# A change to a kernel

A Trainium2 kernel in raw Bass. Each change is traced through the code before it is run; then its result is given, and at the end why.

## The inputs

From the reference program:

~~~python
kernel_name = 'mk_vit_tower_cls_d1_tok_img1024_r4_e984e3'
~~~

The reference program's inputs, by name, type and shape:

~~~text
x: float32 [32, 3, 96, 96]
cls_tok: float32 [1, 1, 256]
L0_tok_W: float32 [256, 768]
L0_tok_b: float32 [256]
L0_tok_class_token: float32 [1, 1, 256]
L0_tok_pos_embedding: float32 [1, 37, 256]
L0_attn_wq_lat: float32 [256, 64]
L0_attn_wk_lat: float32 [256, 64]
L0_attn_wv_lat: float32 [256, 64]
L0_attn_wq_heads: float32 [64, 256]
L0_attn_wk_heads: float32 [64, 256]
L0_attn_wv_heads: float32 [64, 256]
L0_attn_w_proj: float32 [256, 256]
L0_attn_b_proj: float32 [256]
L0_ffn_Win: float32 [256, 64]
L0_ffn_bin_: float32 [64]
L0_ffn_W1: float32 [64, 16]
L0_ffn_b1: float32 [64, 16]
L0_ffn_W2: float32 [64, 16]
L0_ffn_b2: float32 [64]
L0_ffn_Wout: float32 [64, 256]
L0_ffn_bout: float32 [256]
~~~

## The kernel

This version passes the check below. Parts that the changes do not touch are left out, as marked.

~~~python
from contextlib import ExitStack
import concourse.bass as bass
from concourse import mybir
F32 = mybir.dt.float32
BF16 = mybir.dt.bfloat16
ALU = mybir.AluOpType
ACT = mybir.ActivationFunctionType
AX_X = mybir.AxisListType.X
IMAGES = 32
PATCH = 16
GRID = 6
NP = GRID * GRID
T = NP + 2
D = 256
DC = D // 128
KIN = 3 * PATCH * PATCH
KC = KIN // 128
LAT = 64
HEADS = 16
HD = D // HEADS
STRIPS = HEADS // 2
ROWS = 4
M = 64
INNER = 16
KH = INNER // 2
QB = 4
NQ = IMAGES // QB
QT = QB * T
HALF = QT // 2
S3 = 3
CH = [(0, 3), (3, 3), (6, 2)]
VW = HD + 1
EPS = 1e-5
SCALE = float(HD) ** -0.5
SMALL = {"ident": 128, "causal": T, "parity": 2, "side": 2, "block": STRIPS, "tok_bias": DC, "cls2": 2 * DC,
         "pos0": DC, "pos": DC * NP, "bproj": DC, "bout": DC, "fbin": 1, "fw1": KH, "fb1": KH, "fw2": KH, "fb2": 1}
ATT_W = {"wlat": DC * 3 * LAT, "wqk_heads": D, "wv_heads": D}
FFN_W = {"wproj": DC * D, "win": DC * 2 * M, "wout": D}
def columns(fields, name):
    names = list(fields)
    start = sum(fields[n] for n in names[:names.index(name)])
    return slice(start, start + fields[name])
def build(nc, xT, wT, small_in, att_w_in, ffn_w_in, out):
    with ExitStack() as ctx:
        def sb(name, shape, dt=F32):
            return ctx.enter_context(nc.sbuf_tensor(name, shape, dt))
        def ps(name, shape):
            return ctx.enter_context(nc.psum_tensor(name, shape, F32))
        def sem(name):
            return ctx.enter_context(nc.semaphore(name))
        w_tok = sb("w_tok", [128, DC, KC, 128])
# ... lines 52 to 54 left out
        ident = small[:, columns(SMALL, "ident")]
        causal = small[0:HALF, columns(SMALL, "causal")]
        parity = small[:, columns(SMALL, "parity")]
        side = small[:, columns(SMALL, "side")]
        block = small[0:S3 * T, columns(SMALL, "block")]
        tok_bias = small[:, columns(SMALL, "tok_bias")]
        cls2 = small[:, columns(SMALL, "cls2")].rearrange("p (c n) -> p c n", c=DC)
        pos0 = small[:, columns(SMALL, "pos0")]
# ... lines 63 to 67 left out
        fw2, fb2 = small[:, columns(SMALL, "fw2")], small[:, columns(SMALL, "fb2")]
        wlat = att_w[:, columns(ATT_W, "wlat")].rearrange("p (c n) -> p c n", c=DC)
        wqk_heads = att_w[:, columns(ATT_W, "wqk_heads")]
        wvh = att_w[0:LAT, columns(ATT_W, "wv_heads")]
        wproj = ffn_w[:, columns(FFN_W, "wproj")].rearrange("p (c n) -> p c n", c=DC)
        win = ffn_w[:, columns(FFN_W, "win")].rearrange("p (c n) -> p c n", c=DC)
        wout = ffn_w[:, columns(FFN_W, "wout")]
        ident_bf = sb("ident_bf", [HALF, HALF], BF16)
        causal_bf = sb("causal_bf", [HALF, QB * 2, T], BF16)
        posb = sb("posb", [128, DC, NP])
        minus_half = sb("minus_half", [HALF, 2])
        warm = sb("warm", [1, 1])
        x_sb = sb("x_sb", [128, KC, QB * NP])
        hT = sb("hT", [128, DC, QB, T])
        h_bias = sb("h_bias", [128, NQ, DC, QT])
        st1 = sb("st1", [HALF, 2, 6])
        mv1 = sb("mv1", [HALF, 2, 2])
        ve1 = sb("ve1", [HALF, 2])
        rstd1 = sb("rstd1", [HALF, 2])
        xn = sb("xn", [HALF, 2, D])
        xnT = sb("xnT", [128, DC, QT])
        lat_qk = sb("lat_qk", [128, QT])
        lat_v = sb("lat_v", [LAT, QB, S3, T])
        Qm = sb("Qm", [128, DC, QB, 2, T])
        Kz = sb("Kz", [128, DC, QB, 2, T])
# ... lines 93 to 95 left out
        P = sb("P", [HALF, QB, STRIPS, T])
        PT = sb("PT", [S3 * T, QB, len(CH), 2 * T])
# ... lines 98 to 110 left out
        hidw = sb("hidw", [128, KH + 1, QT])
        g = sb("g", [128, QT])
        o = sb("o", [128, DC, QT])
        bank = ps("bank", [128, 8, 512])
        scores = bank[0:HALF, 0:ROWS, 0:QB * 2 * T].rearrange("p r (n k) -> p r n k", k=T)
        hT_ps = bank[:, 4, 0:DC * QB * NP].rearrange("p (c n) -> p c n", c=DC)
        xn2T_ps = bank[:, 5, 0:DC * QT].rearrange("p (c n) -> p c n", c=DC)
        PT_ps = [bank[0:S3 * T, i, 0:2 * len(CH) * 2 * T].rearrange("p (b j n) -> p b j n", b=2, j=len(CH))
                 for i in range(2)]
        h_ps = bank[0:HALF, 2, :].rearrange("p (t d) -> p t d", t=2)
        s_ps = bank[:, 3, 0:QT]
        y_ps = [bank[0:64 + T, 4 + t, 0:STRIPS * 2 * VW].rearrange("p (s a v) -> p s a v", s=STRIPS, a=2)
                for t in range(2)]
        v_ps = [bank[0:S3 * T, 6 + i, :].rearrange("p (b d) -> p b d", b=2) for i in range(2)]
        yT_ps = [bank[:, u, 0:DC * 2 * T].rearrange("p (c t n) -> p c t n", c=DC, t=2) for u in range(2)]
        xnT_ps = bank[:, 3, 0:DC * QT].rearrange("p (c n) -> p c n", c=DC)
        q_ps = bank[:, 4, 0:DC * QT]
        k_ps = bank[:, 5, 0:DC * QT]
        o_ps = bank[:, 2, 0:DC * QT].rearrange("p (c n) -> p c n", c=DC)
        proj_ps = bank[:, 6, 0:DC * QT].rearrange("p (c n) -> p c n", c=DC)
        lqk_ps = bank[:, 7, 0:QT]
        lv_ps = bank[0:LAT, 7, QT:2 * QT].rearrange("p (b t) -> p b t", b=QB)
        h2_ps = bank[0:HALF, 5, :].rearrange("p (t d) -> p t d", t=2)
        w_tok_in, small_in_sem, att_w_sem, ffn_w_sem = (
            sem("w_tok_in"), sem("small_in_sem"), sem("att_w_sem"), sem("ffn_w_sem"))
        warm_done = sem("warm_done")
        x_in = sem("x_in")
        psum_clear, set_dve, set_pool = sem("psum_clear"), sem("set_dve"), sem("set_pool")
        hT_done, hT_kept = sem("hT_done"), sem("hT_kept")
        h_done = sem("h_done")
        st1_done, mv1_done, ve1_done, rstd1_done, xn_made = (
            sem("st1_done"), sem("mv1_done"), sem("ve1_done"), sem("rstd1_done"), sem("xn_made"))
        xnT_done, xnT_kept = sem("xnT_done"), sem("xnT_kept")
        lat_done, lat_kept = sem("lat_done"), sem("lat_kept")
        V_done, V_copied, V_kept = sem("V_done"), sem("V_copied"), sem("V_kept")
        Q_done, Q_kept = sem("Q_done"), sem("Q_kept")
        K_done, K_kept = sem("K_done"), sem("K_kept")
# ... lines 148 to 152 left out
        h_bias_made, h2_bias_made = sem("h_bias_made"), sem("h2_bias_made")
        st2_done, mv2_done, ve2_done, rstd2_done, xn2_made = (
            sem("st2_done"), sem("mv2_done"), sem("ve2_done"), sem("rstd2_done"), sem("xn2_made"))
        xn2T_done, xn2T_kept = sem("xn2T_done"), sem("xn2T_kept")
        s_done, s_kept = sem("s_done"), sem("s_kept")
        hid_made = sem("hid_made")
        hidw_made, g_made = sem("hidw_made"), sem("g_made")
        o_done, o_made, o_out = sem("o_done"), sem("o_made"), sem("o_out")
        x_v = xT.rearrange("q p n -> q p n")
        SET_DVE = 1 + DC + 2 * QB + 3
        blk = ctx.enter_context(nc.Block())
        def again(n):
            return not isinstance(n, int) or n >= 1
        def steps(eng, step):
            step(0, lambda n: 0 <= n < NQ)
            step(1, lambda n: 0 <= n < NQ)
            with eng.Fori(2, NQ - 2) as q:
                step(q, lambda n: True)
            step(NQ - 2, lambda n: 0 <= n < NQ)
            step(NQ - 1, lambda n: 0 <= n < NQ)
        @blk.sync
        def _(sp):
            sp.dma_start(x_sb[:].rearrange("p k n -> p (k n)"), x_v[0]).then_inc(x_in, 16)
            sp.dma_start(small[:], small_in).then_inc(small_in_sem, 16)
            sp.dma_start(w_tok[:, 1], wT[1]).then_inc(w_tok_in, 16)
            sp.dma_start(ffn_w[:], ffn_w_in).then_inc(ffn_w_sem, 16)
            sp.sem_inc(o_out, 16)
            def load(q):
                sp.wait_ge(hT_done, q)
                sp.dma_start(x_sb[:].rearrange("p k n -> p (k n)"),
                             x_v[bass.ds(q, 1)].rearrange("a p n -> (a p) n")).then_inc(x_in, 16)
            def store(q):
                sp.wait_ge(o_made, q + 1)
                sp.dma_start(out[bass.ds(q, 1)].rearrange("a p n -> (a p) n"),
                             o[:].rearrange("p c n -> p (c n)")).then_inc(o_out, 16)
            def step(q, have):
                if have(q + 2):
                    load(q + 2)
                if have(q - 2):
                    store(q - 2)
            load(1)
            steps(sp, step)
            store(NQ - 2)
            store(NQ - 1)
            sp.wait_ge(o_out, 16 * (NQ + 1))
        @blk.gpsimd
        def _(pool):
            pool.memset(minus_half[:], -0.5).then_inc(set_pool, 1)
            pool.memset(Vbd[:], 0.0).then_inc(set_pool, 1)
            pool.wait_ge(set_pool, 2)
            pool.wait_ge(small_in_sem, 16)
            for b in range(QB):
                pool.tensor_copy(Vbd[:, b, :, :, HD], block.unsqueeze(2).to_broadcast([S3 * T, STRIPS, 2]))\
                    .then_inc(set_pool, 1)
            def rstd(ve, r, ready, done, n):
                pool.wait_ge(ready, n + 1)
                pool.tensor_tensor(r[:], ve[:], minus_half[:], ALU.pow).then_inc(done, 1)
            def weigh_hidden(q, part):
                rows = slice(part * KH // 2, (part + 1) * KH // 2)
                pool.wait_ge(hid_made, 2 * q + part + 1)
                if again(q) and part == 0:
                    pool.wait_ge(g_made, q)
                pool.tensor_tensor(hidw[:, rows, :], hid[:, rows, :],
                                   fw2[:, rows].unsqueeze(2).to_broadcast([128, KH // 2, QT]), ALU.mult).then_inc(hidw_made, 1)
            def spread_v(q, first_quad=False):
                if not first_quad:
                    pool.wait_ge(y_done, 2 * q)
                for i in range(2):
                    pool.wait_ge(V_copied, 2 * q + i + 1)
                    for b in (2 * i, 2 * i + 1):
                        last = pool.tensor_tensor(
                            Vbd[:, b, :, :, 0:HD], Vc[:, b, :].rearrange("p (s a d) -> p s a d", s=STRIPS, a=2),
                            block.unsqueeze(2).unsqueeze(3).to_broadcast([S3 * T, STRIPS, 2, HD]), ALU.mult)
                last.then_inc(V_kept, 1)
            def add_bproj(q):
                pool.wait_ge(hT_kept, q + 1)
                pool.tensor_tensor(h_bias[:, bass.ds(q, 1), :, :].rearrange("p a c n -> p (a c) n"),
                                   hT[:].rearrange("p c b t -> p c (b t)"),
                                   bproj.unsqueeze(2).to_broadcast([128, DC, QT]), ALU.add).then_inc(h_bias_made, 1)
            def add_bout(q):
                pool.wait_ge(h2T_made, q + 1)
                pool.tensor_tensor(h2_bias[:, bass.ds(q, 1), :, :].rearrange("p a c n -> p (a c) n"), h2T[:],
                                   boutb.unsqueeze(2).to_broadcast([128, DC, QT]), ALU.add).then_inc(h2_bias_made, 1)
            def norm1(q):
                rstd(ve1, rstd1, ve1_done, rstd1_done, q)
                add_bproj(q)
            norm1(0)
            spread_v(0, first_quad=True)
            norm1(1)
            def step(q, have):
                if have(q + 2):
                    norm1(q + 2)
                if have(q - 1):
                    weigh_hidden(q - 1, 0)
                if have(q + 1):
                    spread_v(q + 1)
                rstd(ve2, rstd2, ve2_done, rstd2_done, q)
                add_bout(q)
                if have(q - 1):
                    weigh_hidden(q - 1, 1)
            steps(pool, step)
            weigh_hidden(NQ - 1, 0)
            weigh_hidden(NQ - 1, 1)
        @blk.scalar
        def _(act):
            act.dma_start(w_tok[:, 0], wT[0]).then_inc(w_tok_in, 16)
            act.dma_start(att_w[:], att_w_in).then_inc(att_w_sem, 16)
            act.wait_ge(set_pool, 1)
            act.activation(warm[:], minus_half[0:1, 0:1], ACT.Exp).then_inc(warm_done, 1)
            act.wait_ge(small_in_sem, 16)
            def keep_xnT(q):
                act.wait_ge(xnT_done, q + 1)
                act.activation(xnT[:], xnT_ps, ACT.Copy).then_inc(xnT_kept, 1)
            def keep_lat(q):
                act.wait_ge(lat_done, q + 1)
                if again(q):
                    act.wait_ge(K_done, q)
                    act.wait_ge(V_done, 2 * q)
                act.activation(lat_qk[:], lqk_ps, ACT.Copy).then_inc(lat_kept, 1)
                act.activation(lat_v[:], lv_ps.unsqueeze(2).to_broadcast([LAT, QB, S3, T]), ACT.Copy).then_inc(lat_kept, 1)
            def copy_v(q):
                if again(q):
                    act.wait_ge(V_kept, q)
                for i in range(2):
                    act.wait_ge(V_done, 2 * q + i + 1)
                    act.activation(Vc[:, 2 * i:2 * i + 2, :], v_ps[i], ACT.Copy).then_inc(V_copied, 1)
            def keep_qk(q):
                act.wait_ge(Q_done, q + 1)
                if again(q):
                    act.wait_ge(S_done, ROWS * q)
                for a in range(2):
                    act.activation(Qm[:, :, :, a, :].rearrange("p c b t -> p (c b) t"),
                                   q_ps.rearrange("p (n t) -> p n t", t=T), ACT.Copy,
                                   scale=parity[:, a:a + 1]).then_inc(Q_kept, 1)
                act.wait_ge(K_done, q + 1)
                for a in range(2):
                    act.activation(Kz[:, :, :, a, :].rearrange("p c b t -> p (c b) t"),
                                   k_ps.rearrange("p (n t) -> p n t", t=T), ACT.Copy,
                                   scale=side[:, a:a + 1]).then_inc(K_kept, 1)
            def exponentials(q):
                for r in range(ROWS):
                    act.wait_ge(sub_done, ROWS * q + r + 1)
                    Pr = P[:, :, 2 * r:2 * r + 2, :]
                    act.activation(Pr, Pr, ACT.Exp, scale=SCALE).then_inc(exp_done, 1)
            def keep_PT(q):
                if again(q):
                    act.wait_ge(y_done, 2 * q)
                for i in range(2):
                    act.wait_ge(PT_done, 2 * q + i + 1)
                    act.activation(PT[:, 2 * i:2 * i + 2, :, :], PT_ps[i], ACT.Copy).then_inc(PT_kept, 1)
            def keep_yT(q):
                act.wait_ge(yT_done, q + 1)
                for u in range(2):
                    act.activation(yT[:].rearrange("p c (t u) n -> p c t u n", u=2)[:, :, :, u, :],
                                   yT_ps[u], ACT.Copy).then_inc(yT_kept, 1)
            def keep_xn2T(q):
                act.wait_ge(xn2T_done, q + 1)
                act.activation(xn2T[:], xn2T_ps, ACT.Copy).then_inc(xn2T_kept, 1)
            def keep_s(q):
                act.wait_ge(s_done, q + 1)
                act.activation(s[:], s_ps, ACT.Identity, bias=fbin[:, 0:1]).then_inc(s_kept, 1)
            def hidden(q, part):
                if part == 0:
                    act.wait_ge(s_kept, q + 1)
                    if again(q):
                        act.wait_ge(hidw_made, 2 * q)
                for k in range(part * KH // 2, (part + 1) * KH // 2):
                    last = act.activation(hid[:, k, :], s[:], ACT.Relu, bias=fb1[:, k:k + 1], scale=fw1[:, k:k + 1])
                last.then_inc(hid_made, 1)
            keep_xnT(0)
            keep_lat(0)
            keep_qk(0)
            copy_v(0)
            keep_xnT(1)
            keep_lat(1)
            def step(q, have):
                exponentials(q)
                keep_PT(q)
                if have(q - 1):
                    keep_xn2T(q - 1)
                    keep_s(q - 1)
                    hidden(q - 1, 0)
                if have(q + 1):
                    copy_v(q + 1)
                keep_yT(q)
                if have(q + 2):
                    keep_xnT(q + 2)
                if have(q + 1):
                    keep_qk(q + 1)
                if have(q - 1):
                    hidden(q - 1, 1)
                if have(q + 2):
                    keep_lat(q + 2)
            steps(act, step)
            keep_xn2T(NQ - 1)
            keep_s(NQ - 1)
            hidden(NQ - 1, 0)
            hidden(NQ - 1, 1)
        @blk.vector
        def _(dve):
            dve.memset(bank[:, 4:6, :], 0.0).then_inc(psum_clear, 1)
            dve.memset(bank[:, 0:2, :], 0.0).then_inc(psum_clear, 1)
            dve.memset(rsum[:], 1.0).then_inc(set_dve, 1)
            dve.wait_ge(small_in_sem, 16)
            for c in range(DC):
                dve.tensor_scalar(posb[:, c, :], pos[:, c, :], tok_bias[:, c:c + 1], None, ALU.add).then_inc(set_dve, 1)
            for b in range(QB):
                dve.tensor_copy(hT[:, :, b, 0], cls2[:, :, 0]).then_inc(set_dve, 1)
                dve.tensor_tensor(hT[:, :, b, 1], cls2[:, :, 1], pos0, ALU.add).then_inc(set_dve, 1)
            dve.tensor_copy(ident_bf[:], ident[0:HALF, 0:HALF]).then_inc(set_dve, 1)
            dve.tensor_copy(causal_bf[:], causal.unsqueeze(1).to_broadcast([HALF, QB * 2, T])).then_inc(set_dve, 1)
            dve.tensor_copy(hidw[:, KH, :], fb2.to_broadcast([128, QT])).then_inc(set_dve, 1)
            dve.wait_ge(set_dve, SET_DVE)
            def keep_hT(q):
                dve.wait_ge(hT_done, q + 1)
                if again(q):
                    dve.wait_ge(h_done, q)
                    dve.wait_ge(h_bias_made, q)
                dve.tensor_tensor(hT[:, 0, :, 2:T],
                                  hT_ps[:, 0, :].rearrange("p (b n) -> p b n", b=QB),
                                  posb[:, 0, :].unsqueeze(1).to_broadcast([128, QB, NP]), ALU.add)
                dve.tensor_tensor(hT[:, 1, :, 2:T],
                                  hT_ps[:, 1, :].rearrange("p (b n) -> p b n", b=QB),
                                  posb[:, 1, :].unsqueeze(1).to_broadcast([128, QB, NP]), ALU.add).then_inc(hT_kept, 1)
            def stats(src, st, mv, ve, st_done, mv_done, ve_done, n, ready):
                dve.wait_ge(ready, n + 1)
                for t in range(2):
                    dve.bn_stats(st[:, t, :], src[:, t, :]).then_inc(st_done, 1)
                dve.wait_ge(st_done, 2 * n + 2)
                dve.nop(nofuse=True)
                for t in range(2):
                    dve.bn_aggr(mv[:, t, :], st[:, t, :]).then_inc(mv_done, 1)
                dve.wait_ge(mv_done, 2 * n + 2)
                dve.tensor_scalar(ve[:], mv[:, :, 1], EPS, None, ALU.add).then_inc(ve_done, 1)
            def normalize(src, mv, r, dst, r_done, made, n, free):
                dve.wait_ge(r_done, n + 1)
                if again(n):
                    dve.wait_ge(free, n)
                for t in range(2):
                    dve.tensor_scalar(dst[:, t, :], src[:, t, :], mv[:, t, 0:1], r[:, t:t + 1],
                                      ALU.subtract, ALU.mult).then_inc(made, 1)
            def stats1(q):
                stats(h_ps, st1, mv1, ve1, st1_done, mv1_done, ve1_done, q, h_done)
            def normalize1(q):
                normalize(h_ps, mv1, rstd1, xn, rstd1_done, xn_made, q, xnT_done)
            def stats2(q):
                stats(h2_ps, st2, mv2, ve2, st2_done, mv2_done, ve2_done, q, h2_done)
            def normalize2(q):
                normalize(h2_ps, mv2, rstd2, xn2, rstd2_done, xn2_made, q, xn2T_done)
            def softmax(q):
                if again(q):
                    dve.wait_ge(PT_done, 2 * q)
                def row_max(r):
                    dve.wait_ge(S_done, ROWS * q + r + 1)
                    dve.tensor_reduce(smax[:, r, :], scores[:, r, :, :], AX_X, ALU.max).then_inc(max_done, 1)
                def subtract(r):
                    dve.wait_ge(max_done, ROWS * q + r + 1)
                    dve.tensor_tensor(P[:, :, 2 * r:2 * r + 2, :],
                                      scores[:, r, :, :].rearrange("p (b a) k -> p b a k", b=QB),
                                      smax[:, r, :].rearrange("p (b a) -> p b a", b=QB).unsqueeze(3)
                                      .to_broadcast([HALF, QB, 2, T]), ALU.subtract).then_inc(sub_done, 1)
                row_max(0)
                for r in range(1, ROWS):
                    row_max(r)
                    subtract(r - 1)
                subtract(ROWS - 1)
            def weighted_values(q):
# ... lines 420 to 427 left out
                for t in range(2):
                    dve.wait_ge(rsum_done, 2 * q + t + 1)
                    dve.tensor_tensor(y[:, t, :].rearrange("p (s a d) -> p s a d", s=STRIPS, a=2),
                                      y_ps[t][:, :, :, 0:HD],
                                      rsum[:, t, :].rearrange("p (s a) -> p s a", a=2).unsqueeze(3)
                                      .to_broadcast([64 + T, STRIPS, 2, HD]), ALU.mult).then_inc(y_made, 1)
            def residual2(q):
                dve.wait_ge(proj_done, q + 1)
                dve.wait_ge(h_bias_made, q + 1)
                if again(q):
                    dve.wait_ge(h2_done, q)
                    dve.wait_ge(h2_bias_made, q)
                dve.tensor_tensor(h2T[:], proj_ps, h_bias[:, bass.ds(q, 1), :, :].rearrange("p a c n -> p (a c) n"),
                                  ALU.add).then_inc(h2T_made, 1)
            def sum_hidden(q):
                dve.wait_ge(hidw_made, 2 * q + 2)
                if again(q):
                    dve.wait_ge(o_done, q)
                dve.tensor_reduce(g[:], hidw[:].rearrange("p k n -> p n k"), AX_X, ALU.add).then_inc(g_made, 1)
            def result(q):
                dve.wait_ge(o_done, q + 1)
                dve.wait_ge(h2_bias_made, q + 1)
                dve.wait_ge(o_out, 16 * (q + 1))
                dve.tensor_tensor(o[:], o_ps, h2_bias[:, bass.ds(q, 1), :, :].rearrange("p a c n -> p (a c) n"),
                                  ALU.add).then_inc(o_made, 1)
            def norm1(q):
                keep_hT(q)
                stats1(q)
                normalize1(q)
            norm1(0)
            norm1(1)
            def step(q, have):
                softmax(q)
                if have(q - 1):
                    normalize2(q - 1)
                if have(q + 2):
                    keep_hT(q + 2)
                if have(q + 2):
                    stats1(q + 2)
                weighted_values(q)
                if have(q + 2):
                    normalize1(q + 2)
                if have(q - 2):
                    sum_hidden(q - 2)
                    result(q - 2)
                residual2(q)
                stats2(q)
# ... lines 475 to 477 left out
            result(NQ - 2)
            sum_hidden(NQ - 1)
            result(NQ - 1)
        @blk.tensor
        def _(pe):
            mm = pe.matmul
            pe.wait_ge(psum_clear, 1)
            pe.wait_ge(w_tok_in, 16 * 2)
            def patches(q, first=False):
                pe.wait_ge(x_in, 16 * (q + 1))
                if first and again(q):
                    pe.wait_ge(hT_kept, q)
                if not first:
                    pe.wait_ge(Q_kept, 2 * (q - 1))
                for c in range(DC):
                    for k in range(KC):
                        last = mm(hT_ps[:, c, :], w_tok[:, c, k, :], x_sb[:, k, :],
                                  start=(k == 0), stop=(k == KC - 1))
                last.then_inc(hT_done, 1)
            def token_major(q):
                pe.wait_ge(hT_kept, q + 1)
                if again(q):
                    pe.wait_ge(xn_made, 2 * q)
                for t in range(2):
                    for c in range(DC):
                        last = pe.transpose(h_ps[:, t, c * 128:(c + 1) * 128],
                                            hT[:, c, 2 * t:2 * t + 2, :].rearrange("p b t -> p (b t)"), ident[:])
                last.then_inc(h_done, 1)
            def xn_transposes(q):
                if not isinstance(q, int) or q >= 3:
                    pe.wait_ge(s_kept, q - 2)
                for t in range(2):
                    pe.wait_ge(xn_made, 2 * q + t + 1)
                    for c in range(DC):
                        last = pe.transpose(xnT_ps[:, c, t * HALF:(t + 1) * HALF], xn[:, t, c * 128:(c + 1) * 128],
                                            ident[0:HALF, 0:HALF])
                last.then_inc(xnT_done, 1)
            def latents(q):
                pe.wait_ge(xnT_kept, q + 1)
                if again(q):
                    pe.wait_ge(V_copied, 2 * q)
                for c in range(DC):
                    mm(lqk_ps, wlat[:, c, 0:2 * LAT], xnT[:, c, :], start=(c == 0), stop=(c == DC - 1))
                for c in range(DC):
                    last = mm(lv_ps.rearrange("p b t -> p (b t)"), wlat[:, c, 2 * LAT:3 * LAT], xnT[:, c, :],
                              start=(c == 0), stop=(c == DC - 1))
                last.then_inc(lat_done, 1)
            def values(q):
                pe.wait_ge(lat_kept, 2 * q + 2)
                for i in range(2):
                    for b in range(2):
                        last = mm(v_ps[i][:, b, :], lat_v[:, 2 * i + b, :, :].rearrange("p s t -> p (s t)"), wvh[:],
                                  start=True, stop=True)
                    last.then_inc(V_done, 1)
            def queries_keys(q):
                pe.wait_ge(lat_kept, 2 * q + 2)
                if again(q):
                    pe.wait_ge(y_made, 2 * q)
                for c in range(DC):
                    last = mm(q_ps[:, c * QT:(c + 1) * QT], wqk_heads[0:LAT, c * 128:(c + 1) * 128],
                              lat_qk[0:LAT, :], start=True, stop=True)
                last.then_inc(Q_done, 1)
                for c in range(DC):
                    last = mm(k_ps[:, c * QT:(c + 1) * QT], wqk_heads[LAT:128, c * 128:(c + 1) * 128],
                              lat_qk[LAT:128, :], start=True, stop=True)
                last.then_inc(K_done, 1)
            def all_scores(q):
                pe.wait_ge(Q_kept, 2 * q + 2)
                pe.wait_ge(K_kept, 2 * q + 2)
                if again(q):
                    pe.wait_ge(yT_kept, 2 * q)
                if not isinstance(q, int) or q + 1 < NQ:
                    pe.wait_ge(xnT_kept, q + 2)
                else:
                    pe.wait_ge(s_kept, q - 1)
                if not isinstance(q, int) or q >= 3:
                    pe.wait_ge(o_made, q - 2)
                for r in range(ROWS):
                    mm(scores[:, r, :, :].rearrange("p n k -> p (n k)"), ident_bf[:],
                       causal_bf[:].rearrange("p n k -> p (n k)"), start=True, stop=False, skip_group_check=True)
                for c in range(DC):
                    for b in range(QB):
                        for half in range(2):
                            r = 2 * c + half
                            rows = slice(64 * half, 64 * half + 64)
                            last = mm(scores[:, r, 2 * b:2 * b + 2, :].rearrange("p a k -> p (a k)"),
                                      Qm[rows, c, b, :, :].rearrange("p a t -> p (a t)"),
                                      Kz[rows, c, b, :, :].rearrange("p a t -> p (a t)"),
                                      start=False, stop=(b == QB - 1), skip_group_check=True)
                            if b == QB - 1:
                                last.then_inc(S_done, 1)
            def p_transposes(q):
                pe.wait_ge(exp_done, ROWS * (q + 1))
                for i in range(2):
                    for b in range(2):
                        for j, (s0, n) in enumerate(CH):
                            last = pe.transpose(PT_ps[i][0:n * T, b, j, :],
                                                P[:, 2 * i + b, s0:s0 + n, :].rearrange("p s k -> p (s k)"),
                                                ident[0:HALF, 0:HALF])
                    last.then_inc(PT_done, 1)
            def attend(q, has_h, has_xn2):
                pe.wait_ge(V_kept, q + 1)
                if has_h:
                    pe.wait_ge(hT_kept, q + 3)
                for t in range(2):
                    pe.wait_ge(PT_kept, 2 * q + t + 1)
                    if has_xn2 and t == 1:
                        pe.wait_ge(xn2T_kept, q)
                    for j, (s0, n) in enumerate(CH):
                        for a in range(2):
                            for u in range(2):
                                b = 2 * t + u
                                last = mm(y_ps[t][64 * u:64 * u + T, s0:s0 + n, a, :],
                                          PT[0:n * T, b, j, a * T:(a + 1) * T], Vbd[0:n * T, b, s0:s0 + n, a, :],
                                          start=True, stop=True)
                    last.then_inc(y_done, 1)
            def y_transposes(q):
                pe.wait_ge(y_made, 2 * q + 2)
                pe.nop(nofuse=True)
                for t in range(2):
                    for c in range(DC):
                        for u in range(2):
                            last = pe.transpose(yT_ps[u][:, c, t, :], y[64 * u:64 * u + T, t, c * 128:(c + 1) * 128],
                                                ident[64 * u:64 * u + T, 64 * u:64 * u + T])
                last.then_inc(yT_done, 1)
            def project(q, has_v):
                pe.wait_ge(yT_kept, 2 * q + 2)
                if has_v:
                    pe.wait_ge(V_copied, 2 * q + 4)
                for c in range(DC):
                    for k in range(DC):
                        last = mm(proj_ps[:, c, :], wproj[:, k, c * 128:(c + 1) * 128],
                                  yT[:, k, :, :].rearrange("p b t -> p (b t)"), start=(k == 0), stop=(k == DC - 1))
                last.then_inc(proj_done, 1)
            def h2_transposes(q, has_k):
                pe.wait_ge(h2T_made, q + 1)
                if has_k:
                    pe.wait_ge(K_kept, 2 * q + 4)
                for t in range(2):
                    for c in range(DC):
                        last = pe.transpose(h2_ps[:, t, c * 128:(c + 1) * 128], h2T[:, c, t * HALF:(t + 1) * HALF], ident[:])
                last.then_inc(h2_done, 1)
            def xn2_transposes(q):
                pe.wait_ge(xn2_made, 2 * q + 2)
                for t in range(2):
                    for c in range(DC):
                        last = pe.transpose(xn2T_ps[:, c, t * HALF:(t + 1) * HALF], xn2[:, t, c * 128:(c + 1) * 128],
                                            ident[0:HALF, 0:HALF])
                last.then_inc(xn2T_done, 1)
            def ffn_in_product(q):
                pe.wait_ge(xn2T_kept, q + 1)
                for c in range(DC):
                    last = mm(s_ps, win[:, c, :], xn2T[:, c, :], start=(c == 0), stop=(c == DC - 1))
                last.then_inc(s_done, 1)
            def ffn_out_product(q):
                pe.wait_ge(g_made, q + 1)
                for c in range(DC):
                    last = mm(o_ps[:, c, :], wout[:, c * 128:(c + 1) * 128], g[:], start=True, stop=True)
                last.then_inc(o_done, 1)
            patches(0, first=True)
            pe.wait_ge(set_dve, SET_DVE)
            token_major(0)
            patches(1, first=True)
            pe.wait_ge(psum_clear, 2)
            xn_transposes(0)
            pe.wait_ge(att_w_sem, 16)
            latents(0)
            token_major(1)
            pe.wait_ge(hT_kept, 2)
            queries_keys(0)
            values(0)
            xn_transposes(1)
            all_scores(0)
            latents(1)
            pe.wait_ge(ffn_w_sem, 16)
            def step(q, have):
                if have(q + 2):
                    patches(q + 2)
                p_transposes(q)
                if have(q - 1):
                    xn2_transposes(q - 1)
                if have(q + 2):
                    token_major(q + 2)
                attend(q, has_h=have(q + 2), has_xn2=have(q - 1))
                if have(q - 1):
                    ffn_in_product(q - 1)
                if have(q + 1):
                    values(q + 1)
                y_transposes(q)
                if have(q + 2):
                    xn_transposes(q + 2)
                if have(q + 1):
                    queries_keys(q + 1)
                if have(q - 2):
                    ffn_out_product(q - 2)
                project(q, has_v=have(q + 1))
                if have(q + 2):
                    latents(q + 2)
                h2_transposes(q, has_k=have(q + 1))
                if have(q + 1):
                    all_scores(q + 1)
# ... lines 679 to 684 left out
def kernel(**inputs):
# ... lines 686 to 689 left out
    def halves(v):
        return v.reshape(DC, 128, -1).transpose(1, 0, 2)
# ... lines 692 to 694 left out
    def pack(fields, parts):
        box = np.zeros((128, sum(fields.values())), np.float32)
        for name in fields:
            v = parts[name].reshape(parts[name].shape[0], -1)
            box[:v.shape[0], columns(fields, name)] = v
        return box
    def inner(v):
        return v.reshape(M, 2, KH).transpose(1, 0, 2).reshape(128, KH)
# ... lines 703 to 740 left out
    for name, v in arrays.items():
        v = np.ascontiguousarray(v)
        feed["in_" + name] = v
        aps.append(nc.dram_tensor("in_" + name, v.shape, F32, kind="ExternalInput").ap())
    out = nc.dram_tensor("out", (NQ, 128, DC * QT), F32, kind="ExternalOutput").ap()
# ... lines 746 to 750 left out
~~~

## The check

Each version is built for the chip and then run in the instruction-level simulator with its race detector on. The run must end, and the outputs must be finite and agree with the reference within bounds. A version can fail by a data race, a semaphore race, a deadlock, NaN or inf, wrong values, a read of memory that it has not written, or a refusal by the build. The simulator fills memory that was never written with NaN and refuses most reads of bytes that still belong to an earlier tile.

## Change 1, to the kernel above

~~~diff
--- before.py
+++ after.py
@@ -26,6 +26,7 @@
 QB = 4
 NQ = IMAGES // QB
 QT = QB * T
+WARM = 11
 HALF = QT // 2
 S3 = 3
 CH = [(0, 3), (3, 3), (6, 2)]
@@ -77,7 +78,9 @@
         posb = sb("posb", [128, DC, NP])
         minus_half = sb("minus_half", [HALF, 2])
         warm = sb("warm", [1, 1])
+        warm_in = sb("warm_in", [128, 512], BF16)
         x_sb = sb("x_sb", [128, KC, QB * NP])
+        x1_sb = sb("x1_sb", [128, KC, QB * NP])
         hT = sb("hT", [128, DC, QB, T])
         h_bias = sb("h_bias", [128, NQ, DC, QT])
         st1 = sb("st1", [HALF, 2, 6])
@@ -118,6 +121,8 @@
         PT_ps = [bank[0:S3 * T, i, 0:2 * len(CH) * 2 * T].rearrange("p (b j n) -> p b j n", b=2, j=len(CH))
                  for i in range(2)]
         h_ps = bank[0:HALF, 2, :].rearrange("p (t d) -> p t d", t=2)
+        hT1_ps = bank[:, 5, 0:DC * QB * NP].rearrange("p (c n) -> p c n", c=DC)
+        h1_ps = bank[0:HALF, 1, :].rearrange("p (t d) -> p t d", t=2)
         s_ps = bank[:, 3, 0:QT]
         y_ps = [bank[0:64 + T, 4 + t, 0:STRIPS * 2 * VW].rearrange("p (s a v) -> p s a v", s=STRIPS, a=2)
                 for t in range(2)]
@@ -131,9 +136,9 @@
         lqk_ps = bank[:, 7, 0:QT]
         lv_ps = bank[0:LAT, 7, QT:2 * QT].rearrange("p (b t) -> p b t", b=QB)
         h2_ps = bank[0:HALF, 5, :].rearrange("p (t d) -> p t d", t=2)
-        w_tok_in, small_in_sem, att_w_sem, ffn_w_sem = (
-            sem("w_tok_in"), sem("small_in_sem"), sem("att_w_sem"), sem("ffn_w_sem"))
-        warm_done = sem("warm_done")
+        w_tok_in = [sem("w_tok0_in"), sem("w_tok1_in")]
+        small_in_sem, att_w_sem, ffn_w_sem = sem("small_in_sem"), sem("att_w_sem"), sem("ffn_w_sem")
+        warm_set, warm_done = sem("warm_set"), sem("warm_done")
         x_in = sem("x_in")
         psum_clear, set_dve, set_pool = sem("psum_clear"), sem("set_dve"), sem("set_pool")
         hT_done, hT_kept = sem("hT_done"), sem("hT_kept")
@@ -159,7 +164,8 @@
         hidw_made, g_made = sem("hidw_made"), sem("g_made")
         o_done, o_made, o_out = sem("o_done"), sem("o_made"), sem("o_out")
         x_v = xT.rearrange("q p n -> q p n")
-        SET_DVE = 1 + DC + 2 * QB + 3
+        SET_H = 1 + DC + 2
+        SET_DVE = SET_H + 3
         blk = ctx.enter_context(nc.Block())
         def again(n):
             return not isinstance(n, int) or n >= 1
@@ -174,11 +180,11 @@
         def _(sp):
             sp.dma_start(x_sb[:].rearrange("p k n -> p (k n)"), x_v[0]).then_inc(x_in, 16)
             sp.dma_start(small[:], small_in).then_inc(small_in_sem, 16)
-            sp.dma_start(w_tok[:, 1], wT[1]).then_inc(w_tok_in, 16)
+            sp.dma_start(x1_sb[:].rearrange("p k n -> p (k n)"), x_v[1]).then_inc(x_in, 16)
             sp.dma_start(ffn_w[:], ffn_w_in).then_inc(ffn_w_sem, 16)
             sp.sem_inc(o_out, 16)
             def load(q):
-                sp.wait_ge(hT_done, q)
+                sp.wait_ge(hT_done, 2 * q)
                 sp.dma_start(x_sb[:].rearrange("p k n -> p (k n)"),
                              x_v[bass.ds(q, 1)].rearrange("a p n -> (a p) n")).then_inc(x_in, 16)
             def store(q):
@@ -190,7 +196,6 @@
                     load(q + 2)
                 if have(q - 2):
                     store(q - 2)
-            load(1)
             steps(sp, step)
             store(NQ - 2)
             store(NQ - 1)
@@ -225,7 +230,7 @@
                             block.unsqueeze(2).unsqueeze(3).to_broadcast([S3 * T, STRIPS, 2, HD]), ALU.mult)
                 last.then_inc(V_kept, 1)
             def add_bproj(q):
-                pool.wait_ge(hT_kept, q + 1)
+                pool.wait_ge(hT_kept, 2 * q + 2)
                 pool.tensor_tensor(h_bias[:, bass.ds(q, 1), :, :].rearrange("p a c n -> p (a c) n"),
                                    hT[:].rearrange("p c b t -> p c (b t)"),
                                    bproj.unsqueeze(2).to_broadcast([128, DC, QT]), ALU.add).then_inc(h_bias_made, 1)
@@ -233,15 +238,16 @@
                 pool.wait_ge(h2T_made, q + 1)
                 pool.tensor_tensor(h2_bias[:, bass.ds(q, 1), :, :].rearrange("p a c n -> p (a c) n"), h2T[:],
                                    boutb.unsqueeze(2).to_broadcast([128, DC, QT]), ALU.add).then_inc(h2_bias_made, 1)
-            def norm1(q):
+            def rstd1_of(q):
                 rstd(ve1, rstd1, ve1_done, rstd1_done, q)
+            for q in range(2):
                 add_bproj(q)
-            norm1(0)
+                rstd1_of(q)
             spread_v(0, first_quad=True)
-            norm1(1)
             def step(q, have):
                 if have(q + 2):
-                    norm1(q + 2)
+                    rstd1_of(q + 2)
+                    add_bproj(q + 2)
                 if have(q - 1):
                     weigh_hidden(q - 1, 0)
                 if have(q + 1):
@@ -255,7 +261,8 @@
             weigh_hidden(NQ - 1, 1)
         @blk.scalar
         def _(act):
-            act.dma_start(w_tok[:, 0], wT[0]).then_inc(w_tok_in, 16)
+            for c in range(DC):
+                act.dma_start(w_tok[:, c], wT[c]).then_inc(w_tok_in[c], 16)
             act.dma_start(att_w[:], att_w_in).then_inc(att_w_sem, 16)
             act.wait_ge(set_pool, 1)
             act.activation(warm[:], minus_half[0:1, 0:1], ACT.Exp).then_inc(warm_done, 1)
@@ -276,7 +283,7 @@
                 for i in range(2):
                     act.wait_ge(V_done, 2 * q + i + 1)
                     act.activation(Vc[:, 2 * i:2 * i + 2, :], v_ps[i], ACT.Copy).then_inc(V_copied, 1)
-            def keep_qk(q):
+            def keep_q(q):
                 act.wait_ge(Q_done, q + 1)
                 if again(q):
                     act.wait_ge(S_done, ROWS * q)
@@ -284,6 +291,7 @@
                     act.activation(Qm[:, :, :, a, :].rearrange("p c b t -> p (c b) t"),
                                    q_ps.rearrange("p (n t) -> p n t", t=T), ACT.Copy,
                                    scale=parity[:, a:a + 1]).then_inc(Q_kept, 1)
+            def keep_k(q):
                 act.wait_ge(K_done, q + 1)
                 for a in range(2):
                     act.activation(Kz[:, :, :, a, :].rearrange("p c b t -> p (c b) t"),
@@ -321,9 +329,9 @@
                 last.then_inc(hid_made, 1)
             keep_xnT(0)
             keep_lat(0)
-            keep_qk(0)
+            keep_q(0)
+            keep_xnT(1)
             copy_v(0)
-            keep_xnT(1)
             keep_lat(1)
             def step(q, have):
                 exponentials(q)
@@ -338,7 +346,8 @@
                 if have(q + 2):
                     keep_xnT(q + 2)
                 if have(q + 1):
-                    keep_qk(q + 1)
+                    keep_q(q + 1)
+                    keep_k(q + 1)
                 if have(q - 1):
                     hidden(q - 1, 1)
                 if have(q + 2):
@@ -350,30 +359,24 @@
             hidden(NQ - 1, 1)
         @blk.vector
         def _(dve):
-            dve.memset(bank[:, 4:6, :], 0.0).then_inc(psum_clear, 1)
+            dve.memset(warm_in[:], 0.0).then_inc(warm_set, 1)
             dve.memset(bank[:, 0:2, :], 0.0).then_inc(psum_clear, 1)
             dve.memset(rsum[:], 1.0).then_inc(set_dve, 1)
             dve.wait_ge(small_in_sem, 16)
             for c in range(DC):
                 dve.tensor_scalar(posb[:, c, :], pos[:, c, :], tok_bias[:, c:c + 1], None, ALU.add).then_inc(set_dve, 1)
-            for b in range(QB):
-                dve.tensor_copy(hT[:, :, b, 0], cls2[:, :, 0]).then_inc(set_dve, 1)
-                dve.tensor_tensor(hT[:, :, b, 1], cls2[:, :, 1], pos0, ALU.add).then_inc(set_dve, 1)
-            dve.tensor_copy(ident_bf[:], ident[0:HALF, 0:HALF]).then_inc(set_dve, 1)
-            dve.tensor_copy(causal_bf[:], causal.unsqueeze(1).to_broadcast([HALF, QB * 2, T])).then_inc(set_dve, 1)
-            dve.tensor_copy(hidw[:, KH, :], fb2.to_broadcast([128, QT])).then_inc(set_dve, 1)
-            dve.wait_ge(set_dve, SET_DVE)
-            def keep_hT(q):
-                dve.wait_ge(hT_done, q + 1)
-                if again(q):
-                    dve.wait_ge(h_done, q)
-                    dve.wait_ge(h_bias_made, q)
-                dve.tensor_tensor(hT[:, 0, :, 2:T],
-                                  hT_ps[:, 0, :].rearrange("p (b n) -> p b n", b=QB),
-                                  posb[:, 0, :].unsqueeze(1).to_broadcast([128, QB, NP]), ALU.add)
-                dve.tensor_tensor(hT[:, 1, :, 2:T],
-                                  hT_ps[:, 1, :].rearrange("p (b n) -> p b n", b=QB),
-                                  posb[:, 1, :].unsqueeze(1).to_broadcast([128, QB, NP]), ALU.add).then_inc(hT_kept, 1)
+            dve.tensor_copy(hT[:, :, :, 0], cls2[:, :, 0].unsqueeze(2).to_broadcast([128, DC, QB])).then_inc(set_dve, 1)
+            dve.tensor_tensor(hT[:, :, :, 1], cls2[:, :, 1].unsqueeze(2).to_broadcast([128, DC, QB]),
+                              pos0.unsqueeze(2).to_broadcast([128, DC, QB]), ALU.add).then_inc(set_dve, 1)
+            dve.wait_ge(set_dve, SET_H)
+            def keep_hT(q, src=hT_ps):
+                for c in range(DC):
+                    dve.wait_ge(hT_done, 2 * q + c + 1)
+                    if again(q) and c == 0:
+                        dve.wait_ge(h_done, q)
+                        dve.wait_ge(h_bias_made, q)
+                    dve.tensor_tensor(hT[:, c, :, 2:T], src[:, c, :].rearrange("p (b n) -> p b n", b=QB),
+                                      posb[:, c, :].unsqueeze(1).to_broadcast([128, QB, NP]), ALU.add).then_inc(hT_kept, 1)
             def stats(src, st, mv, ve, st_done, mv_done, ve_done, n, ready):
                 dve.wait_ge(ready, n + 1)
                 for t in range(2):
@@ -391,10 +394,10 @@
                 for t in range(2):
                     dve.tensor_scalar(dst[:, t, :], src[:, t, :], mv[:, t, 0:1], r[:, t:t + 1],
                                       ALU.subtract, ALU.mult).then_inc(made, 1)
-            def stats1(q):
-                stats(h_ps, st1, mv1, ve1, st1_done, mv1_done, ve1_done, q, h_done)
-            def normalize1(q):
-                normalize(h_ps, mv1, rstd1, xn, rstd1_done, xn_made, q, xnT_done)
+            def stats1(q, src=h_ps):
+                stats(src, st1, mv1, ve1, st1_done, mv1_done, ve1_done, q, h_done)
+            def normalize1(q, src=h_ps):
+                normalize(src, mv1, rstd1, xn, rstd1_done, xn_made, q, xnT_done)
             def stats2(q):
                 stats(h2_ps, st2, mv2, ve2, st2_done, mv2_done, ve2_done, q, h2_done)
             def normalize2(q):
@@ -450,12 +453,20 @@
                 dve.wait_ge(o_out, 16 * (q + 1))
                 dve.tensor_tensor(o[:], o_ps, h2_bias[:, bass.ds(q, 1), :, :].rearrange("p a c n -> p (a c) n"),
                                   ALU.add).then_inc(o_made, 1)
-            def norm1(q):
-                keep_hT(q)
-                stats1(q)
-                normalize1(q)
-            norm1(0)
-            norm1(1)
+            keep_hT(0)
+            dve.tensor_copy(ident_bf[:], ident[0:HALF, 0:HALF]).then_inc(set_dve, 1)
+            dve.tensor_copy(causal_bf[:], causal.unsqueeze(1).to_broadcast([HALF, QB * 2, T])).then_inc(set_dve, 1)
+            dve.tensor_copy(hidw[:, KH, :], fb2.to_broadcast([128, QT])).then_inc(set_dve, 1)
+            stats1(0)
+            keep_hT(1, hT1_ps)
+            normalize1(0)
+            stats1(1, h1_ps)
+            normalize1(1, h1_ps)
+            dve.wait_ge(K_done, 1)
+            for a in range(2):
+                dve.tensor_scalar(Kz[:, :, :, a, :].rearrange("p c b t -> p (c b) t"),
+                                  k_ps.rearrange("p (n t) -> p n t", t=T), side[:, a:a + 1], None,
+                                  ALU.mult).then_inc(K_kept, 1)
             def step(q, have):
                 softmax(q)
                 if have(q - 1):
@@ -481,26 +492,20 @@
         @blk.tensor
         def _(pe):
             mm = pe.matmul
-            pe.wait_ge(psum_clear, 1)
-            pe.wait_ge(w_tok_in, 16 * 2)
-            def patches(q, first=False):
-                pe.wait_ge(x_in, 16 * (q + 1))
-                if first and again(q):
-                    pe.wait_ge(hT_kept, q)
-                if not first:
-                    pe.wait_ge(Q_kept, 2 * (q - 1))
-                for c in range(DC):
-                    for k in range(KC):
-                        last = mm(hT_ps[:, c, :], w_tok[:, c, k, :], x_sb[:, k, :],
-                                  start=(k == 0), stop=(k == KC - 1))
+            pe.wait_ge(warm_set, 1)
+            for _ in range(WARM):
+                mm(bank[:, 7, :], warm_in[:, 0:128], warm_in[:], start=True, stop=True)
+            def patches(q, c, src=x_sb, dst=hT_ps):
+                for k in range(KC):
+                    last = mm(dst[:, c, :], w_tok[:, c, k, :], src[:, k, :], start=(k == 0), stop=(k == KC - 1))
                 last.then_inc(hT_done, 1)
-            def token_major(q):
-                pe.wait_ge(hT_kept, q + 1)
-                if again(q):
+            def token_major(q, dst=h_ps):
+                pe.wait_ge(hT_kept, 2 * q + 2)
+                if not isinstance(q, int) or q >= 2:
                     pe.wait_ge(xn_made, 2 * q)
                 for t in range(2):
                     for c in range(DC):
-                        last = pe.transpose(h_ps[:, t, c * 128:(c + 1) * 128],
+                        last = pe.transpose(dst[:, t, c * 128:(c + 1) * 128],
                                             hT[:, c, 2 * t:2 * t + 2, :].rearrange("p b t -> p (b t)"), ident[:])
                 last.then_inc(h_done, 1)
             def xn_transposes(q):
@@ -522,13 +527,12 @@
                     last = mm(lv_ps.rearrange("p b t -> p (b t)"), wlat[:, c, 2 * LAT:3 * LAT], xnT[:, c, :],
                               start=(c == 0), stop=(c == DC - 1))
                 last.then_inc(lat_done, 1)
-            def values(q):
+            def values(q, i):
                 pe.wait_ge(lat_kept, 2 * q + 2)
-                for i in range(2):
-                    for b in range(2):
-                        last = mm(v_ps[i][:, b, :], lat_v[:, 2 * i + b, :, :].rearrange("p s t -> p (s t)"), wvh[:],
-                                  start=True, stop=True)
-                    last.then_inc(V_done, 1)
+                for b in range(2):
+                    last = mm(v_ps[i][:, b, :], lat_v[:, 2 * i + b, :, :].rearrange("p s t -> p (s t)"), wvh[:],
+                              start=True, stop=True)
+                last.then_inc(V_done, 1)
             def queries_keys(q):
                 pe.wait_ge(lat_kept, 2 * q + 2)
                 if again(q):
@@ -578,7 +582,7 @@
             def attend(q, has_h, has_xn2):
                 pe.wait_ge(V_kept, q + 1)
                 if has_h:
-                    pe.wait_ge(hT_kept, q + 3)
+                    pe.wait_ge(hT_kept, 2 * q + 6)
                 for t in range(2):
                     pe.wait_ge(PT_kept, 2 * q + t + 1)
                     if has_xn2 and t == 1:
@@ -634,25 +638,32 @@
                 for c in range(DC):
                     last = mm(o_ps[:, c, :], wout[:, c * 128:(c + 1) * 128], g[:], start=True, stop=True)
                 last.then_inc(o_done, 1)
-            patches(0, first=True)
-            pe.wait_ge(set_dve, SET_DVE)
+            pe.wait_ge(x_in, 16 * 2)
+            for c in range(DC):
+                pe.wait_ge(w_tok_in[c], 16)
+                patches(0, c)
+            patches(1, 0, x1_sb, hT1_ps)
             token_major(0)
-            patches(1, first=True)
-            pe.wait_ge(psum_clear, 2)
+            patches(1, 1, x1_sb, hT1_ps)
+            pe.wait_ge(psum_clear, 1)
+            token_major(1, h1_ps)
             xn_transposes(0)
             pe.wait_ge(att_w_sem, 16)
             latents(0)
-            token_major(1)
-            pe.wait_ge(hT_kept, 2)
             queries_keys(0)
-            values(0)
+            values(0, 0)
             xn_transposes(1)
+            pe.wait_ge(set_dve, SET_DVE)
             all_scores(0)
+            values(0, 1)
             latents(1)
             pe.wait_ge(ffn_w_sem, 16)
             def step(q, have):
                 if have(q + 2):
-                    patches(q + 2)
+                    pe.wait_ge(x_in, 16 * (q + 3))
+                    pe.wait_ge(Q_kept, 2 * (q + 1))
+                    for c in range(DC):
+                        patches(q + 2, c)
                 p_transposes(q)
                 if have(q - 1):
                     xn2_transposes(q - 1)
@@ -662,7 +673,8 @@
                 if have(q - 1):
                     ffn_in_product(q - 1)
                 if have(q + 1):
-                    values(q + 1)
+                    for i in range(2):
+                        values(q + 1, i)
                 y_transposes(q)
                 if have(q + 2):
                     xn_transposes(q + 2)
~~~

### Trace

1. The diff, in order.
   - `WARM = 11`; new `warm_in` (bf16, 1024 bytes per partition) and `x1_sb` (6 x 144 x 4 = 3456 bytes).
   - New PSUM views: `hT1_ps` in bank 5 and `h1_ps` in bank 1.
   - `w_tok_in` becomes two semaphores, `warm_set` is new, and `SET_H` and `SET_DVE` are recounted.
   - Sync: quad 1 is loaded into `x1_sb`; `load` waits for `hT_done` at `2 * q`.
   - Pool: `add_bproj` waits for `hT_kept` at `2 * q + 2`; prologue order changes.
   - Scalar: both `w_tok` DMAs; `keep_qk` is split; the prologue drops `keep_k(0)` and moves `copy_v(0)`.
   - Vector: the memset of banks 4 and 5 goes; `keep_hT` waits and increments per c; DVE writes quad 0's `Kz`.
   - Tensor: warm matmuls into bank 7, `patches` per c, `values` per i, new prologue.

2. Sizes: T = 38, HALF = 76, QT = 152, KC = 6, NP x QB = 144. Does the removed memset leave bytes unwritten? `y_ps` covers partitions 0 to 101 and 272 columns in banks 4 and 5, with partitions 38 to 63 never written by `attend`. `q_ps` and `k_ps` write 304 columns on all 128 partitions of those banks before `attend(0)`. The gap rows are therefore written. Lines of `weighted_values` are left out, but quad 0's gap rows held the same q and k products before the change.

3. Banks 0 and 1: `PT_ps` needs rows 76 to 113 of the third chunk initialised. `dve.memset(bank[:, 0:2, :], 0.0)` remains, now the only `psum_clear` increment, and the PE waits for 1 before `token_major(1, h1_ps)`. That precedes every other use of banks 0 and 1.

4. Inputs. `x_in` is incremented by two loads in flight, but the PE's first wait is for 32, their full sum. `load(2)` waits for `hT_done` 4, after all four initial patch groups. In step 0 the PE waits for 48, and `load(3)` needs `hT_done` 6, hence after that wait. Each `w_tok_in[c]` has one DMA and one wait for 16. These counts close.

5. `set_dve`: rsum 1, posb 2, the two hT instructions 2, giving `SET_H` = 5; three later copies give 8. DVE waits for 5 before `keep_hT(0)`. The PE waits for 8 before `all_scores(0)`. Does `sum_hidden(0)` read `hidw[:, KH, :]` unordered? DVE waits for `S_done` in `softmax(0)`, and the PE increments that only after its wait for 8, so the write is ordered before the read. The PE's use of `ident` follows `hT_kept`, which follows DVE's wait for `small_in_sem`.

6. Prologue liveness.
   - PE `token_major(0)` needs `hT_kept` 2; `patches(1, 1)` follows and gives `hT_done` 4.
   - DVE runs `stats1(0)`, then `keep_hT(1)`, needing `h_done` 1 and `h_bias_made` 1. Pool runs `add_bproj(0)` first.
   - `token_major(1)` needs `hT_kept` 4 and gives `h_done` 2. `normalize1(1)` needs `xnT_done` 1, from `xn_transposes(0)`, which needs only `xn_made` 2.
   - `queries_keys(0)` needs `lat_kept` 2, and DVE then gets `K_done` 1.
   - `all_scores(0)` needs `Q_kept` 2, `K_kept` 2 and `xnT_kept` 2. `keep_xnT(1)` now precedes `copy_v(0)`, whose second half needs `values(0, 1)`, issued after the scores.
   - `latents(1)` needs `V_copied` 2; `keep_lat(1)` comes last. No cycle results.

7. Reuse in the prologue. `h1_ps` in bank 1 is read by `stats1(1)` and `normalize1(1)`; `xn_transposes(1)` waits for `xn_made` 4 before the scores write bank 1. `token_major(2)` waits for `xn_made` 4. `q_ps` and `k_ps` overwrite banks 4 and 5 after `hT_kept` 4. Bank 7 receives the zero products, then latents with `start=True`, all from the PE in order. All of these close.

8. `K_kept` has two producers: DVE for quad 0, ACT from quad 1. ACT's `keep_k(1)` waits for `K_done` 2, whose matmuls are issued after `all_scores(0)` waited for `K_kept` 2. The increments cannot mix. The `Kz` overwrite follows `keep_q(1)`'s wait for `S_done` 4. DVE's `tensor_scalar` takes one PSUM input and an SBUF scalar, writing SBUF, which is legal.

9. The per-c handshake. `patches(0, 0)` ends with `hT_done` 1 after six matmuls into `hT_ps[:, 0, :]`. DVE then runs `dve.wait_ge(hT_done, 2 * q + c + 1)` with value 1 and reads `src[:, 0, :]`. Meanwhile the PE waits only for `pe.wait_ge(w_tok_in[c], 16)` and issues `patches(0, 1)` into `hT_ps[:, 1, :]`. Which banks? `hT_ps = bank[:, 4, 0:DC * QB * NP]`: c = 0 is columns 0 to 143 and c = 1 is columns 144 to 287 of the same bank 4, all four quadrants.

10. Does any line order that read against those writes? `patches(q, c)` contains no wait. The next PE wait for `hT_kept` is in `token_major(0)`, after both halves. The columns are disjoint, so no value is lost by overlap of addresses. The Trainium skill's page on PSUM (Partial Sum Buffer) says that two engines on one bank and quadrant at once collide, even at disjoint columns, and that the guard must be by bank and quadrant.

11. Can they really meet? DVE reads 144 columns directly after `hT_done` 1. The PE goes on with six fp32 matmuls over 144 columns once the second weight half is in; both DMAs were issued back to back on ACT. Overlap is possible on the first quad, depending on when `w_tok[:, 1]` lands.

12. Other trips. Quad 1: `patches(1, 0)` and `patches(1, 1)` share bank 5. `keep_hT(1)` waits for 3, `h_done` 1 and `h_bias_made` 1; `token_major(0)` comes just before `patches(1, 1)`, so none of them covers its writes. Middle trip q = 3: `patches(5, 1)` and DVE's c = 0 read of bank 4 are again unordered, though `softmax(3)` before the read may cover the time. Last such trip, q = 5, loads quad 7 with waits 15 and 16, the same pattern. Previously one increment came after both halves.

13. Remaining counts: `attend` waits for `hT_kept` `2 * q + 6`, which is quad q + 2 complete (6 at q = 0). `add_bproj` waits for both halves. Pool's `rstd1_of(q + 2)` before `add_bproj(q + 2)` keeps the former order. These hold.

14. Weighing: counts, initialisation and liveness hold. The one fault found is DVE reading one half of bank 4 or 5 while the PE writes the other half with nothing ordering them. It arises on the first quad, ahead of any output. Values would probably be right if the detector looked only at byte ranges, which is the main doubt. The forecast is a data race in the form of a PSUM bank conflict.

Verdict before the run: it fails with a data race (chance of passing: 40 in 100).

### Result

The version failed with a data race.

~~~text
PsumBankConflict: PSUM bank conflict (core 0): DVE READ(bank) and the earlier PE WRITE(bank) both use PSUM bank 4, partitions 0-31, and nothing orders them: the earlier instruction is PE instruction #23 and engine DVE is only synchronized with PE instructions through #17.
Prior Instruction I-989 :  PE Matmult out=[dt.float32@bank_set+2192:[[4096, 128], [1, 144]]] in=[dt.float32@x_sb_set+720:[[864, 128], [1, 144]], dt.float32@w_tok_set+1408:[[1536, 128], [1, 128]]] start_tensor_calc=False stop_tensor_calc=True tile_size=(128, 128) tile_position=(0, 0)  update:S[hT_done]++1
Current Instruction I-547 : DVE TensorTensor wait:S[hT_done]>=1 out=[dt.float32@hT_set+2:[[304, 128], [38, 4], [1, 36]]] in=[dt.float32@bank_set+2048:[[4096, 128], [1, 144]], dt.float32@posb_set:[[72, 128], [0, 4], [1, 36]]] op=AluOpType.add  update:S[hT_kept]++1
~~~

## Trying a fix

Steps 9 and 10 found it. PE #23 is 11 warm matmuls plus both six-matmul halves; #17 ends half 0, all that `hT_done` >= 1 covers. Offsets 2192 and 2048 lie 144 columns apart in bank 4. Step 12's bank 5 and loop reads share this wait.

~~~diff
--- before.py
+++ after.py
@@ -371,6 +371,6 @@
             dve.wait_ge(set_dve, SET_H)
             def keep_hT(q, src=hT_ps):
-                for c in range(DC):
-                    dve.wait_ge(hT_done, 2 * q + c + 1)
+                dve.wait_ge(hT_done, 2 * q + DC)
+                for c in range(DC):
                     if again(q) and c == 0:
                         dve.wait_ge(h_done, q)
~~~

The wait for `2 * q + DC` orders both halves' writes before either read, for quads 0 and 1 and every later one. PE reaches `hT_done` 4 needing only `hT_kept` 2, so no cycle appears. The matmul and increment splits, `x1_sb` and the separate weight semaphores stay. The remaining risk is a second fault further on, such as the shared `K_kept` or the gap rows, hidden by this early stop; the recount finds none. Chance of passing: 86 in 100.

The patched version passed the check.

The run confirms that one wait for both halves satisfies the check; the patched version was not run on a chip. The patch cures the fault. It gives up DVE's early add of half 0 while the PE fills half 1, although the split increments remain. The forecast's "needing only `hT_kept` 2" is false: the PE also waits for `warm_set` 1, `x_in` 32 and both `w_tok_in`, none of which depends on `keep_hT`.

## Why change 1 failed

The deciding rule is in the message and in the Trainium skill's page on PSUM (Partial Sum Buffer): two engines in one bank and quadrant collide even at disjoint columns. A chip would be harmed whenever the accesses overlap in time: a hardware error, and mostly wrong data for the reader. Before the change, one `last.then_inc(hT_done, 1)` came after both halves, and DVE waited for it before either read.

The trace in hindsight. Steps 9 and 10 decided it, and both hold. The result settles the doubt in step 14 about byte ranges: between two engines in PSUM, the checker goes by bank and quadrant. Step 12's quad 1 and later trips had the same missing order. No run shows them failing, and the patched version's wait covers them too. Step 2's last sentence is false for bank 4: in both versions `patches(2)` comes after `queries_keys(0)` and before `attend(0)`, so the 272 columns of the gap rows there hold quad 2's patch products, and only bank 5 still holds k products. The rows are written all the same. Step 2 touched the left-out lines of `weighted_values`, but the verdict did not rest on them.

To carry over. When a handshake over a PSUM tile is split into parts so that the reader can start early, check whether the parts lie in different banks (or quadrants). At disjoint columns of one bank and quadrant, each write by one engine must still be ordered before or after the other engine's read.
